# Token embedding, gated convolutional state-space mixer and mixture-of-experts feed-forward layer

A Trainium2 kernel in raw Bass, and a series of changes to it. Each change is traced through the code, then its result is given.

The kernel runs one instruction block per engine and orders them with explicit semaphores. A first phase pipelines four groups of 1024 tokens: it gathers embedding rows, projects, normalizes and projects again, then applies a short convolution and a SiLU. The state-space part is then a pair of matmuls per channel with Toeplitz matrices, 16 channels to a step for 16 steps. The sync queue loads these matrices into a ring of ten slots, two transfers per load, and refills a slot once `ssm_done` shows that the tensor engine has finished with it. A last loop over eight token residues does the output projection, a second normalization and the shared and per-residue experts, while the sync queue brings stored rows back and writes results out.

## The inputs

The reference program's inputs, by name, type and shape:

~~~text
x: int32 [32, 128]
L0_tok_emb0: float32 [5000, 256]
L0_tok_emb1: float32 [10000, 64]
L0_tok_emb2: float32 [10000, 16]
L0_tok_emb3: float32 [7000, 4]
L0_tok_proj0: float32 [256, 256]
L0_tok_proj1: float32 [256, 64]
L0_tok_proj2: float32 [256, 16]
L0_tok_proj3: float32 [256, 4]
L0_attn_w1_w: float32 [256, 256]
L0_attn_w1_b: float32 [256]
L0_attn_v1_w: float32 [256, 256]
L0_attn_v1_b: float32 [256]
L0_attn_w2_w: float32 [256, 256]
L0_attn_w2_b: float32 [256]
L0_attn_conv_w: float32 [256, 1, 3]
L0_attn_A: float32 [256, 16]
L0_attn_B_ssm: float32 [256, 16]
L0_attn_C_ssm: float32 [256, 16]
L0_attn_D_ssm: float32 [256]
L0_ffn_t_emb: float32 [4, 256]
L0_ffn_sw1: float32 [256, 512]
L0_ffn_sb1: float32 [512]
L0_ffn_sw3: float32 [256, 512]
L0_ffn_sb3: float32 [512]
L0_ffn_sw2: float32 [512, 256]
L0_ffn_sb2: float32 [256]
L0_ffn_w1: float32 [8, 256, 256]
L0_ffn_b1: float32 [8, 256]
L0_ffn_w2: float32 [8, 256, 256]
L0_ffn_b2: float32 [8, 256]
~~~

## The kernel

This version passes the check below. Parts that the changes do not touch are left out, as marked.

~~~python
from contextlib import ExitStack
import concourse.bass as bass
from concourse import mybir
F32 = mybir.dt.float32
F32R = mybir.dt.float32r
F16 = mybir.dt.float16
I32 = mybir.dt.int32
ALU = mybir.AluOpType
ACT = mybir.ActivationFunctionType
AX_X = mybir.AxisListType.X
P = 128
BATCH, SEQ, D = 32, 128, 256
VOCAB = 32000
CAT = 384
KC = CAT // P
HALVES = D // P
RES = 8
GROUPS = BATCH * SEQ // (P * RES)
GTOK = P * RES
BLK = 512
STATES = 16
HS = 512
HR = 256
UNITS = 8
EMB_SCALE = float(D) ** 0.5
EPS = 1e-5
CH = 16
NQ = D // CH
TRIGHT, TLEFT = 4, 6
TRING = TRIGHT + TLEFT
YLEN = 256
PAIRS = CH // 2
HALF = SEQ // 2
C_W1B, C_V1B, C_CONV = 0, 2, 4
C_A, C_B, C_C, C_D = 10, 42, 74, 106
C_SB1, C_SB3, C_B1 = 108, 112, 116
NSMALL = 132
OLD, SHARED, NEW = range(3)
PLAN = [(OLD, 0, 0), (OLD, 1, 1), (SHARED, 0, 2), (SHARED, 1, 0), (SHARED, 2, 2), (SHARED, 3, 0), (NEW, 0, 2), (NEW, 1, 3)]
LEAD = 5
X1, V = range(2)
PROJ = [(X1, 0), (X1, 1), (V, 0), (X1, 2), (V, 1), (X1, 3), (V, 2), (V, 3)]
X1_AT = [PROJ.index((X1, g)) for g in range(4)]
def slot_of(r):
    return 3 * r % RES
def tower(nc, ids, table, small, rows, w_a, w_b, w_e, kernel_rows, h_rows, out):
    ctx = ExitStack()
    with ctx:
        _tower(nc, ctx, ids, table, small, rows, w_a, w_b, w_e, kernel_rows, h_rows, out)
def _tower(nc, ctx, ids, table, small, rows, w_a, w_b, w_e, kernel_rows, h_rows, out):
    def sem(name):
        return ctx.enter_context(nc.semaphore(name))
    def sb(stack, name, shape, dt, side):
        return stack.enter_context(nc.sbuf_tensor(name, shape, dt, side=side))
    R, L = "right", "left"
# ... lines 56 to 112 left out
    mem_row = ExitStack()
    first_row = sb(mem_row, "first_row", [P, 1, D], F32, L)
    mem_row.close()
    ex1_lo = sb(ctx, "ex1_lo", [P, 2, BLK], F32R, L)
# ... lines 117 to 130 left out
    ps = [ctx.enter_context(nc.psum_tensor(f"ps{i}", [P, BLK], F32)) for i in range(8)]
    CATP, EMBP, HNP, XP, MM = ps[0:2], ps[2:4], ps[4], ps[5], ps[6:8]
# ... lines 133 to 135 left out
    rows_in = sem("rows_in")
    first_row_in = sem("first_row_in")
    ident_step = sem("ident_step")
    half_set = sem("half_set")
# ... lines 140 to 146 left out
    k_pool = sem("k_pool")
    k_out = sem("k_out")
    bias_scaled = sem("bias_scaled")
    bias_step = sem("bias_step")
    cat_zero = sem("cat_zero")
    mask_step = sem("mask_step")
    gathered = [sem(f"gathered{r}") for r in range(RES)]
    cat_tr = sem("cat_tr")
    catT_hi_done = sem("catT_hi_done")
    catT_lo_done = sem("catT_lo_done")
    emb_done = sem("emb_done")
    h_done = sem("h_done")
    h_stored = [sem(f"h_stored{s}") for s in range(4)]
    stats_done = sem("stats_done")
    aggr_done = sem("aggr_done")
    eps_done = sem("eps_done")
    rstd_done = sem("rstd_done")
    shift_done = sem("shift_done")
    hn_first = sem("hn_first")
    hn_done = sem("hn_done")
    hn_turned = sem("hn_turned")
    hnT_hi_done = sem("hnT_hi_done")
    hnT_lo_done = sem("hnT_lo_done")
    mm_done = sem("mm_done")
    mm_evac = sem("mm_evac")
    mid_done = sem("mid_done")
    conv_left = sem("conv_left")
    conv_done = sem("conv_done")
    sil_done = sem("sil_done")
    x_turned = sem("x_turned")
    x_hi_done = sem("x_hi_done")
    x_lo_done = sem("x_lo_done")
    toep_in = [sem(f"toep_in{s}") for s in range(TRING)]
    ssm_done = sem("ssm_done")
    y_low = sem("y_low")
    y_done = sem("y_done")
    yt_filled = sem("yt_filled")
    z_done = sem("z_done")
    piece_sem = [sem(f"piece_in{n}") for n in range(9)]
    w_hi_done = sem("w_hi_done")
    w_lo_done = [sem("w_lo_dve"), sem("w_lo_pool")]
    ex_in = [sem(f"ex_in{s}") for s in range(2)]
    ex_hi_done = sem("ex_hi_done")
    ex_done = sem("ex_done")
    h_back = [sem(f"h_back{s}") for s in range(2)]
    h_biased = sem("h_biased")
    zc_hi_done = sem("zc_hi_done")
    zc_lo_done = sem("zc_lo_done")
    w2_done = sem("w2_done")
    h2_done = sem("h2_done")
    stats2_done = sem("stats2_done")
    aggr2_done = sem("aggr2_done")
    eps2_done = sem("eps2_done")
    rstd2_done = sem("rstd2_done")
    h2n_done = sem("h2n_done")
    h2_biased = sem("h2_biased")
    tr2_done = sem("tr2_done")
    h2nT_hi_done = sem("h2nT_hi_done")
    h2nT_lo_done = sem("h2nT_lo_done")
    up_done = sem("up_done")
    act_done = sem("act_done")
    gated = sem("gated")
    hid_hi_done = sem("hid_hi_done")
    hid_lo_done = sem("hid_lo_done")
    l2_done = sem("l2_done")
    l2_half_done = sem("l2_half_done")
    o_done = sem("o_done")
    stored = [sem(f"stored{s}") for s in range(2)]
    def f32(ap):
        return ap.bitcast(F32)
    def need(eng, signal, count, passed=None, value=1):
        if isinstance(count, int):
            if count > 0:
                eng.wait_ge(signal, count)
            return
        if passed is not None:
            eng.compute_val(count)
            eng.wait_ge(passed, value)
        eng.wait_ge(signal, count)
    def phase_a(i):
        def there(back):
            return 0 <= i - back < GROUPS if isinstance(i, int) else True
        out_ = []
        def add(name, back, index):
            if there(back):
                out_.append((name, i - back if back else i, index))
        def behind(name, r, lag, positions=range(RES)):
            at = (r - 3 - lag) % RES
            if at in positions:
                add(name, 1 if r >= 3 + lag else 2, positions.index(at))
        for r in range(RES):
            add("cat", 0, r)
            behind("out", r, 1)
            back, pair = (0, r - 3) if r >= 3 else (1, RES - 2)
            first_group = isinstance(i, int) and i == back
            def add_norm():
                if r % 2:
                    add("norm", back, pair)
                    add("norm", back, pair + 1)
# ... lines 246 to 262 left out
            add("mm", 2, 5 + r) if r < 3 else add("mm", 1, r - 3)
        return out_
    def need_hn(eng, i, r):
        if isinstance(i, int) and i <= 0:
            if i == 0:
                eng.wait_ge(hn_first, r + 1)
        else:
            need(eng, hn_done, RES * (i - 1) + r + 1)
    def run_phase_a(eng, tasks):
        def body(i):
            for name, group, index in phase_a(i):
                if name in tasks:
                    tasks[name](group, index)
        body(0)
        body(1)
        with eng.Fori(2, GROUPS) as i:
            body(i)
        body(GROUPS)
        body(GROUPS + 1)
    K_FIRST = 1 + 2 * 5 + 1
    BIAS_STEPS = 1 + 2 * RES
    def hn_bank():
        return HNP[:, :].rearrange("c (r h p) -> c h p r", r=2, h=HALVES)
    def hnT_at(t, i, pair):
        v = t[:, bass.ds(i & 1, 1), :, :].rearrange("c o h (p r) -> c (o h) p r", r=RES)
        return v[:, :, :, 2 * pair:2 * pair + 2]
    def x_bank():
        return XP[:, :].rearrange("u (b c) -> u c b", b=4)
    def x_at(t, i, u):
        k, half = u // 2, u % 2
        return t[:, half * P:(half + 1) * P, bass.ds(8 * i + 4 * k, 4)]
    def toep(q):
        slot = q % TRING
        return toep_r[:, slot, :, :, :, :] if slot < TRIGHT else toep_l[:, slot - TRIGHT, :, :, :, :]
    def y_part(q, bank, w):
        v = ps[2 * (q % 2) + bank][:, :].rearrange("t (c w b) -> t b w c", w=2, b=BATCH)
        return v[:, :, w, :]
    def y_at(q, bank):
        first = q * CH + bank * CH // 2
        return y_sb[:, :, first:first + CH // 2]
    def yt_bank(u):
        return ps[4 * (1 - u // 8) + u % 4]
    def tr2_bank(e, g):
        bank = ps[5 if isinstance(e, int) and e == 0 and g % 2 else 7]
        return bank[:, 0:D].rearrange("c (h p) -> c h p", h=HALVES)
    def w2_bank(e, g):
        return ps[(4, 5, 6, 3)[g] if isinstance(e, int) and e == 0 else 6]
    def z_cols(e, g):
        r = (3 * e) & (RES - 1)
        v = v_sb[:, :, g * GTOK:(g + 1) * GTOK].rearrange("c h (p r) -> c h r p", r=RES)
        return v[:, :, bass.ds(r, 1), :].rearrange("c h o p -> c h (o p)")
    free = o_sb[:, :, :, :].rearrange("p a g c -> p (a g c)")
    raws = [raw_w2, stage[:, 2:4, :], stage[:, 0, :], stage[:, 1, :]] + [free[:, n * BLK:(n + 1) * BLK] for n in range(4)]
    raws += [stage[:, 2:4, :]]
    his = [w2_hi[:, :, :].rearrange("p k n -> p (k n)"), ex1_hi[:, :, :]] + [sw_hi[:, n, :] for n in range(6)]
    los = [w2_lo[:, :, :].rearrange("p k n -> p (k n)"), ex1_lo[:, :, :]] + [sw_lo[:, n, :] for n in range(6)]
    his, los = his + [ex0_hi[:, :, :]], los + [ex0_lo[:, :, :]]
    sources = [w_b[:, 0, :], w_e[RES - 1]] + [w_b[:, n, :] for n in range(1, 7)] + [w_e[0]]
    LO_BY = (1, 1, 0, 0, 0, 0, 0, 0, 1)
    PIECES = [(raws[n], his[n], los[n], piece_sem[n], 16, LO_BY[n], LO_BY[:n + 1].count(LO_BY[n]), sources[n])
              for n in range(9)]
    block = ctx.enter_context(nc.Block())
    @block.sync
    def _(sp):
        sp.dma_start(x_ids[:, :, :], ids.rearrange("(g p r) -> p g r", p=P, r=RES)).then_inc(ids_in, 16)
        sp.dma_start(vec[:, :], small).then_inc(vec_in, 16)
        sp.dma_start(raw_a[:, 0:KC * D], w_a[:, 0:KC * D]).then_inc(wa_in, 16)
        def h_store(i, r):
            need(sp, h_done, RES * i + r + 1, ids_in, 16)
            sp.dma_start(h_rows[slot_of(r), :, bass.ds(i, 1), :].rearrange("p o c -> p (o c)"),
                         h_ring[:, r % 4, :]).then_inc(h_stored[r % 4], 16)
        def h_load(e, par):
            sp.dma_start(h_in[:, par, :, :],
                         h_rows[bass.ds(e, 1), :, :, :].rearrange("o p g c -> (o p) g c")).then_inc(h_back[par], 16)
        def toep_part(q, h, t):
            src = bass.AP(kernel_rows.tensor, q * PAIRS * 2 * YLEN + 2 * (h * HALF + t),
                          [[2, HALF], [2 * YLEN, PAIRS], [1, 2 * (SEQ - t)]])
            dst = toep(q)[h::2, :, t:, :, :].rearrange("p j t c w -> p j (t c w)").bitcast(F32)
            sp.dma_start(dst, src).then_inc(toep_in[q % TRING], 16)
        def toep_load(q):
            toep_part(q, 0, HALF if q >= TRING else 0)
            toep_part(q, 1, 0)
        def piece_in(n):
            raw, _, _, signal, _, _, _, src = PIECES[n]
            sp.dma_start(raw, src).then_inc(signal, 16)
        for r in range(RES):
            h_store(0, r)
            if r == 0:
                sp.dma_start(raw_a[:, KC * D:], w_a[:, KC * D:]).then_inc(wa_in, 16)
                piece_in(0)
        sp.dma_start(bias_row[:, 0:1, :], bass.AP(rows.tensor, D, [[0, P], [D, 1], [1, D]])).then_inc(rows_in, 16)
        sp.dma_start(bias_e[:, :, :], bass.AP(rows.tensor, 2 * D, [[0, P], [D, RES], [1, D]])).then_inc(rows_in, 16)
        for i in range(1, GROUPS - 1):
            for r in range(RES):
                h_store(i, r)
        last = GROUPS - 1
        h_store(last, 0)
        sp.wait_ge(k_out, 16)
        sp.wait_ge(wv_lo_done, 2)
        toep_load(0)
        toep_load(1)
        h_store(last, 1)
        toep_load(2)
        h_store(last, 2)
        sp.wait_ge(w_lo_done[1], 1)
        toep_load(3)
        h_store(last, 3)
        sp.wait_ge(cat_tr, RES * last + 6)
        toep_load(4)
        h_store(last, 4)
        h_store(last, 5)
        sp.wait_ge(emb_done, RES * last + 7)
        toep_load(5)
        h_store(last, 6)
        h_store(last, 7)
        toep_load(6)
        sp.wait_ge(hn_turned, 4 * GROUPS)
        for s in range(4):
            sp.wait_ge(h_stored[s], 16 * 2 * GROUPS)
        toep_load(7)
        sp.wait_ge(mm_done, 8 * last)
        toep_load(8)
        toep_load(9)
        for q in range(TRING, NQ):
            sp.wait_ge(ssm_done, 2 * (q - TRING + 1))
            toep_load(q)
            if q == TRING:
                sp.wait_ge(mm_done, 8 * GROUPS)
                sp.dma_start(first_row[:, :, :], bass.AP(rows.tensor, 0, [[0, P], [D, 1], [1, D]])).then_inc(first_row_in, 16)
        def store(e, par):
            need(sp, o_done, GROUPS * e + GROUPS, ids_in, 16)
            r = (3 * e) & (RES - 1)
            dst = out.rearrange("(g p r) c -> r p g c", p=P, r=RES)
            sp.dma_start(dst[bass.ds(r, 1), :, :, :].rearrange("o p g c -> (o p) g c"),
                         o_sb[:, par, :, :]).then_inc(stored[par], 16)
        def piece_used(n):
            sp.wait_ge(w_lo_done[PIECES[n][5]], PIECES[n][6])
        sp.wait_ge(ssm_done, 2 * (TRING - 3))
        h_load(0, 0)
        for n in range(1, 4):
            piece_in(n)
        sp.wait_ge(bias_step, BIAS_STEPS)
        sp.dma_start(w2_bias, bass.AP(rows.tensor, 0, [[0, P], [D, 1], [1, D]])).then_inc(rows_in, 16)
        sp.wait_ge(ssm_done, 2 * NQ)
        for n in range(4, 8):
            piece_in(n)
        h_load(1, 1)
        sp.wait_ge(w_lo_done[1], 2)
        piece_in(8)
        sp.wait_ge(h2_done, GROUPS)
        h_load(2, 0)
        store(0, 0)
        h_load(3, 1)
        with sp.Fori(0, 2) as i:
            store(2 * i + 1, 1)
            h_load(2 * i + 4, 0)
            store(2 * i + 2, 0)
            h_load(2 * i + 5, 1)
        store(RES - 3, 1)
        store(RES - 2, 0)
        dst = out.rearrange("(g p r) c -> r p g c", p=P, r=RES)[3 * (RES - 1) % RES]
        for g in range(GROUPS):
            sp.wait_ge(o_done, GROUPS * (RES - 1) + g + 1)
            sp.dma_start(dst[:, g, :], o_sb[:, 1, g, :]).then_inc(stored[1], 16)
        sp.wait_ge(stored[0], 16 * RES // 2)
        sp.wait_ge(stored[1], 16 * (RES // 2 - 1 + GROUPS))
    @block.gpsimd
    def _(pool):
        nc.gpsimd.memset(ident[:, :], 0.0).then_inc(ident_step, 1)
        nc.gpsimd.memset(zero[:, :], 0.0)
        nc.gpsimd.memset(minus_half[:, :], -0.5).then_inc(half_set, 1)
        nc.gpsimd.memset(x_pad[:, :, :, :], 0.0).then_inc(pad_zero, 1)
        nc.gpsimd.memset(k_row[:, :, :, :].rearrange("p n c w -> p (n c w)").bitcast(F32), 0.0).then_inc(row_zero, 1)
        def gather(i, r):
# ... lines 437 to 443 left out
            pool.indirect_dma_start(cat[:, r, :], None, table,
                                    bass.IndirectOffsetOnAxis(ap=x_ids[:, i, r:r + 1], axis=0),
                                    bounds_check=VOCAB - 1, oob_is_err=False).then_inc(gathered[r], 16)
        def power_pair(n, m):
            pool.wait_ge(eps_done, n // 2 + 1)
            nc.gpsimd.tensor_tensor(rstd[:, m:m + 2], rstd[:, m:m + 2], minus_half[:, :].broadcast_to([P, 2]),
                                    ALU.pow).then_inc(rstd_done, 2)
        def power_step(n, m, s_eps, s_rstd):
            need(pool, s_eps, n + 1, half_set)
            nc.gpsimd.tensor_tensor(rstd[:, m:m + 1], rstd[:, m:m + 1], minus_half[:, :], ALU.pow).then_inc(s_rstd, 1)
        k_steps = 0
        def k_link(ins):
            nonlocal k_steps
            k_steps += 1
            ins.then_inc(k_pool, 1)
        def double(k, first, n_states):
            n = 1 << k
            at = slice(first, first + n_states)
            by = abar[:, k, at].rearrange("p (s o) -> p s o", o=1).broadcast_to([P, n_states, n])
            k_link(nc.gpsimd.tensor_tensor(power[:, at, n:2 * n], power[:, at, 0:n], by, ALU.mult))
        def fold(half, first, width, keep):
            at = half * STATES + first
            k_link(nc.gpsimd.tensor_tensor(power[:, at:at + width, :], power[:, at:at + width, :],
                                           power[:, at + keep:at + keep + width, :], ALU.add))
# ... lines 468 to 496 left out
        def piece_lo(n):
            src, hi, lo, _, _, _, _, _ = PIECES[n]
            pool.wait_ge(w_hi_done, n + 1)
            nc.gpsimd.tensor_tensor(lo, src, f32(hi), ALU.subtract).then_inc(w_lo_done[1], 1)
        def wv_part(m):
            pool.wait_ge(wa_hi, 2)
            nc.gpsimd.tensor_tensor(wv_lo[:, m, :, :].rearrange("p k n -> p (k n)"),
                                    raw_a[:, (KC + 2 * m) * D:(KC + 2 * m + 2) * D],
                                    f32(wv_hi[:, m, :, :].rearrange("p k n -> p (k n)")),
                                    ALU.subtract).then_inc(wv_lo_done, 1)
# ... lines 507 to 532 left out
        def link(ins):
            nonlocal steps
            steps += 1
            ins.then_inc(bias_step, 1)
            pool.wait_ge(bias_step, steps)
# ... lines 538 to 545 left out
        def expert_in(n, par):
            x = (n + (RES - 1)) & (RES - 1)
            pool.dma_start(stage[:, 2 * par:2 * par + 2, :],
                           w_e[bass.ds(x, 1), :, :, :].rearrange("o p k n -> (o p) k n")).then_inc(ex_in[par], 16)
        def expert_split(n, par, times):
            to = 1 - par
            need(pool, ex_in[par], 16 * times - 16, half_set)
            nc.gpsimd.tensor_copy(ex_hi[to][:, :, :], stage[:, 2 * par:2 * par + 2, :]).then_inc(ex_hi_done, 1)
            need(pool, ex_hi_done, n - 1, half_set)
            nc.gpsimd.tensor_tensor(ex_lo[to][:, :, :], stage[:, 2 * par:2 * par + 2, :], f32(ex_hi[to][:, :, :]),
                                    ALU.subtract).then_inc(ex_done, 1)
            need(pool, ex_done, n - 1, half_set)
        def mixer_lo(e, g):
            need(pool, zc_hi_done, GROUPS * e + g + 1, half_set)
            nc.gpsimd.tensor_tensor(zc_lo[:, g, :, :], z_cols(e, g), f32(zc_hi[:, g, :, :]),
                                    ALU.subtract).then_inc(zc_lo_done, 1)
        def mixer_bias(e, par, g):
            need(pool, h2n_done, GROUPS * e + g + 1, half_set)
            at = h2_sb[:, par, g, :]
            nc.gpsimd.tensor_tensor(at, at, bias_e[:, bass.ds(e, 1), :].rearrange("p o c -> p (o c)"),
                                    ALU.add).then_inc(h2_biased, 1)
        def mixer_1():
# ... lines 568 to 594 left out
        def add_w2_bias(par, times, row=w2_bias):
            need(pool, h_back[par], 16 * times, half_set)
            at = h_in[:, par, :, :]
            nc.gpsimd.tensor_tensor(at, at, row[:, :, :].broadcast_to([P, GROUPS, D]), ALU.add).then_inc(h_biased, 1)
        def slot(e, par, times, load=True, bias=True):
            if isinstance(e, int) and e == 0:
                mixer_1()
            else:
                mixer(e + 1, 1 - par, times if bias else None)
            if load:
                expert_in(e + 3, 1 - par)
            need(pool, l2_done, UNITS * e + 2, half_set)
            expert_split(e + 2, par, times)
        pool.wait_ge(first_row_in, 16)
        add_w2_bias(0, 1, first_row)
        pool.wait_ge(h_biased, 1)
        piece_lo(1)
# ... lines 612 to 625 left out
    def _(act):
# ... lines 627 to 632 left out
        def piece_hi(n):
            src, hi, _, signal, count, _, _, _ = PIECES[n]
            act.wait_ge(signal, count)
            nc.scalar.copy(hi, src).then_inc(w_hi_done, 1)
        def cat_hi(i, r):
            n = RES * i + r
# ... lines 639 to 668 left out
        def hn_hi(i, pair):
            need(act, hn_turned, 4 * i + pair + 1)
            nc.scalar.copy(hnT_at(hnT_hi, i, pair), hn_bank()).then_inc(hnT_hi_done, 1)
        def x_hi_part(i, u, last_one=False):
            if isinstance(i, int) and i == GROUPS - 1 and u == 3 and not last_one:
                return
            need(act, x_turned, 4 * i + u + 1)
            nc.scalar.copy(x_at(x_hi, i, u), x_bank()).then_inc(x_hi_done, 1)
# ... lines 677 to 691 left out
        def silu(i, g):
            need(act, conv_done, 4 * i + g + 1)
            by_half = x_sil[:, g, :, :].rearrange("c b (k h) -> c b h k", h=2)
            mid = x_mid[:, g % 2, :, :].rearrange("c b (h k) -> c b h k", h=2)
            nc.scalar.activation(by_half[:, :, ::-1, ::-1], mid, ACT.Silu).then_inc(sil_done, 1)
# ... lines 697 to 706 left out
        def zc(e, g):
            n = GROUPS * e + g
            if isinstance(e, int) and e == 0:
                act.wait_ge(z_done, 8 + 2 * g + 2)
            need(act, w2_done, n - 3)
            nc.scalar.copy(zc_hi[:, g, :, :], z_cols(e, g)).then_inc(zc_hi_done, 1)
        def turn2_hi(e, par, g):
            need(act, tr2_done, GROUPS * e + g + 1)
            nc.scalar.copy(h2nT_hi[:, par, :, g * P:(g + 1) * P], tr2_bank(e, g)).then_inc(h2nT_hi_done, 1)
        def activate(e, n):
# ... lines 717 to 721 left out
            else:
                x = (e + (RES - 1)) & (RES - 1) if kind == OLD else e
                nc.scalar.activation(act_out[:, n % 4, :], ps[bank][:, :], ACT.Gelu,
                                     bias=vec[:, bass.ds(C_B1 + 2 * x + j, 1)]).then_inc(act_done, 1)
        def hidden_hi(e, n):
            kind, j, bank = PLAN[n]
            if kind == SHARED:
                need(act, gated, 4 * e + j + 1)
            else:
                need(act, act_done, UNITS * e + n + 1)
            nc.scalar.mul(hid_hi[:, n % 4, :], act_out[:, n % 4, :], 0.5 if kind == SHARED else 0.25).then_inc(hid_hi_done, 1)
# ... lines 733 to 762 left out
    def _(dve):
# ... lines 764 to 766 left out
        def link(ins):
            nonlocal steps
            steps += 1
            ins.then_inc(k_step, 1)
            dve.wait_ge(k_step, steps)
# ... lines 772 to 783 left out
        def square(k):
            link(nc.vector.tensor_tensor(abar[:, k + 1, :], abar[:, k, :], abar[:, k, :], ALU.mult))
        def double(k):
            n = 1 << k
            by = abar[:, k, :].rearrange("p (s o) -> p s o", o=1).broadcast_to([P, HALVES * STATES, n])
            link(nc.vector.tensor_tensor(power[:, :, n:2 * n], power[:, :, 0:n], by, ALU.mult))
            square(k)
        def last_square():
            square(5)
            assert steps == K_FIRST
# ... lines 794 to 799 left out
        def cat_lo(i, r):
            need(dve, catT_hi_done, RES * i + r + 1)
            nc.vector.tensor_tensor(catT_lo[:, r % 2, :, :].rearrange("p k n -> p (k n)"), CATP[r % 2][:, 0:CAT],
                                    f32(catT_hi[:, r % 2, :, :].rearrange("p k n -> p (k n)")),
                                    ALU.subtract).then_inc(catT_lo_done, 1)
            if isinstance(i, int) and RES * i + r in beside_cat:
                beside_cat[r]()
        def bn_stats(src, m, s_stats):
            nc.vector.bn_stats(stat[:, m, :], src).then_inc(s_stats, 1)
        def bn_aggr(n, m, s_stats, s_aggr):
            need(dve, s_stats, n + 1, pad_zero)
            nc.vector.bn_aggr(mv[:, m, :], stat[:, m, :]).then_inc(s_aggr, 1)
        def add_eps(n, m, s_aggr, s_eps):
            need(dve, s_aggr, n + 1)
            nc.vector.tensor_scalar(rstd[:, m:m + 1], mv[:, m, 1:2], EPS, None, ALU.add).then_inc(s_eps, 1)
        def normalize(n, src, dst, m, s_rstd, s_out):
            need(dve, s_rstd, n + 1)
            nc.vector.tensor_scalar(dst, src, mv[:, m, 0:1], rstd[:, m:m + 1], ALU.subtract, ALU.mult).then_inc(s_out, 1)
        def stats(i, r):
            n = RES * i + r
            need(dve, h_done, n + 1, pad_zero)
            bn_stats(h_ring[:, r % 4, :], r % 4, stats_done)
        def aggr(i, r):
            bn_aggr(RES * i + r, r % 4, stats_done, aggr_done)
        def eps(i, r):
            m = r % 4
            need(dve, aggr_done, RES * i + r + 2)
            nc.vector.tensor_scalar(rstd[:, m:m + 2], mv[:, m:m + 2, 1], EPS, None, ALU.add).then_inc(eps_done, 1)
        def norm(i, r):
            n = RES * i + r
            m = r % 4
            if isinstance(i, int) and i == 0:
                dve.wait_ge(rstd_done, n + 1)
                nc.vector.scalar_tensor_tensor(shift[:, m:m + 1], mv[:, m, 0:1], -1.0, rstd[:, m:m + 1], ALU.mult,
                                               ALU.mult).then_inc(shift_done, 1)
            else:
                normalize(n, h_ring[:, m, :], hn[:, m, :], m, rstd_done, hn_done)
        def hn_lo(i, pair):
            need(dve, hnT_hi_done, 4 * i + pair + 1)
            nc.vector.tensor_tensor(hnT_at(hnT_lo, i, pair), hn_bank(), f32(hnT_at(hnT_hi, i, pair)),
                                    ALU.subtract).then_inc(hnT_lo_done, 1)
        def x_lo_part(i, u, last_one=False):
            if isinstance(i, int) and i == GROUPS - 1 and u == 3 and not last_one:
                return
            need(dve, x_hi_done, 4 * i + u + 1)
            nc.vector.tensor_tensor(x_at(x_lo, i, u), x_bank(), x_at(x_hi, i, u), ALU.subtract).then_inc(x_lo_done, 1)
        def conv_before(i, g):
            c = C_CONV + 3 * (g % 2)
            need(dve, mm_evac, 8 * i + X1_AT[g] + 1)
            nc.vector.scalar_tensor_tensor(x_mid[:, g % 2, :, :], x_pad[:, g % 2, :, 0:SEQ], vec[:, c:c + 1],
                                           x_mid[:, g % 2, :, :], ALU.mult, ALU.add).then_inc(conv_left, 1)
        def conv_after(i, g):
            c = C_CONV + 3 * (g % 2)
            need(dve, conv_left, 4 * i + g + 1)
            nc.vector.scalar_tensor_tensor(x_mid[:, g % 2, :, :], x_pad[:, g % 2, :, 2:SEQ + 2], vec[:, c + 2:c + 3],
                                           x_mid[:, g % 2, :, :], ALU.mult, ALU.add).then_inc(conv_done, 1)
        run_phase_a(dve, {"cat": cat_lo, "stats": stats, "norm": norm, "aggr": aggr, "conv_left": conv_before, "eps": eps,
                            "conv_right": conv_after, "hn": hn_lo, "x": x_lo_part})
        def piece_lo(n):
            src, hi, lo, _, _, _, _, _ = PIECES[n]
            dve.wait_ge(w_hi_done, n + 1)
            nc.vector.tensor_tensor(lo, src, f32(hi), ALU.subtract).then_inc(w_lo_done[0], 1)
        def z_part(u):
            half, k = u // 8, u % 8
            dve.wait_ge(yt_filled, u + 1)
            at = v_sb[:, half, k * BLK:(k + 1) * BLK]
            nc.vector.tensor_tensor(at, yt_bank(u)[:, :], at, ALU.mult).then_inc(z_done, 1)
        for q in range(NQ):
            for bank in range(2):
                dve.wait_ge(y_low, 2 * q + bank + 1)
                nc.vector.tensor_tensor(y_at(q, bank), y_part(q, bank, 0), y_at(q, bank), ALU.add).then_inc(y_done, 1)
            if q == 1:
                x_lo_part(GROUPS - 1, 3, last_one=True)
            if q > NQ // 2:
                z_part(q - NQ // 2 - 1)
        z_part(NQ // 2 - 1)
        def mixer_out(e, par, g):
            n = GROUPS * e + g
# ... lines 878 to 885 left out
        def mixer_stats(e, g):
            n = GROUPS * e + g
            bn_aggr(n, g, stats2_done, aggr2_done)
            add_eps(n, g, aggr2_done, eps2_done)
        def mixer_norm(e, par, g):
            normalize(GROUPS * e + g, h2_sb[:, par, g, :], h2n[:, g, :], g, rstd2_done, h2n_done)
        def turn2_lo(e, par, g):
            need(dve, h2nT_hi_done, GROUPS * e + g + 1)
            nc.vector.tensor_tensor(h2nT_lo[:, par, :, g * P:(g + 1) * P], tr2_bank(e, g),
                                    f32(h2nT_hi[:, par, :, g * P:(g + 1) * P]), ALU.subtract).then_inc(h2nT_lo_done, 1)
        def gate(e, n):
            kind, j, bank = PLAN[n]
            if kind == SHARED:
                need(dve, act_done, UNITS * e + n + 1)
                nc.vector.scalar_tensor_tensor(act_out[:, n % 4, :], ps[bank + 1][:, :], vec[:, C_SB3 + j:C_SB3 + j + 1],
                                               act_out[:, n % 4, :], ALU.add, ALU.mult).then_inc(gated, 1)
        def hidden_lo(e, n):
            kind, j, bank = PLAN[n]
            need(dve, hid_hi_done, UNITS * e + n + 1)
            nc.vector.scalar_tensor_tensor(hid_lo[:, n % 4, :], act_out[:, n % 4, :], 0.5 if kind == SHARED else 0.25,
                                           f32(hid_hi[:, n % 4, :]), ALU.mult, ALU.subtract).then_inc(hid_lo_done, 1)
        def finish(e, par, times):
            last_slot = isinstance(e, int) and e == RES - 1
            if last_slot:
                dve.wait_ge(l2_half_done, 1)
# ... lines 911 to 914 left out
            for g in range(GROUPS):
                if last_slot and g == 2:
                    dve.wait_ge(l2_done, UNITS * RES)
                nc.vector.tensor_tensor(o_sb[:, par, g, :], ps[4 + g // 2][:, (g % 2) * D:(g % 2 + 1) * D],
                                        h2_sb[:, par, g, :], ALU.add).then_inc(o_done, 1)
        def slot(e, par, ahead, before, times=0):
# ... lines 921 to 955 left out
        finish(RES - 1, 1, 16 * 3)
    @block.tensor
    def _(pe):
        def three(out_, hi, lo, rhs_hi, rhs_lo, start, stop, shared_bank=False):
            kw = {"skip_group_check": True} if shared_bank else {}
            nc.tensor.matmul(out_, hi, rhs_hi, start=start, stop=False, **kw)
            nc.tensor.matmul(out_, hi, rhs_lo, start=False, stop=False, **kw)
            return nc.tensor.matmul(out_, lo, rhs_hi, start=False, stop=stop, **kw)
        def cat_turn(i, r):
            need(pe, gathered[r], 16 * (i + 1))
            need(pe, catT_lo_done, RES * i + r - 1)
            for k in range(KC):
                last = nc.tensor.transpose(CATP[r % 2][:, k * P:(k + 1) * P], cat[:, r, k * P:(k + 1) * P], ident[:, :])
            last.then_inc(cat_tr, 1)
        def embed(i, r):
            n = RES * i + r
            need(pe, catT_lo_done, n + 1)
            need(pe, h_done, n - 1)
            if isinstance(i, int) and n == 0:
                pe.wait_ge(wa_lo, 1)
            for k in range(KC):
# ... lines 977 to 979 left out
        def hn_turn(i, pair):
            need_hn(pe, i, 2 * pair + 1)
            need(pe, hnT_lo_done, 4 * i + pair)
            for r in range(2):
                for half in range(HALVES):
                    at = (r * HALVES + half) * P
                    last = nc.tensor.transpose(HNP[:, at:at + P], hn[:, (2 * pair + r) % 4, half * P:(half + 1) * P],
                                               ident[:, :])
            last.then_inc(hn_turned, 1)
        def x_turn(i, u, last_one=False):
            if isinstance(i, int) and i == GROUPS - 1 and u == 3 and not last_one:
                return
            need(pe, sil_done, 4 * i + u + 1)
            need(pe, x_lo_done, 4 * i + u)
            for b in range(4):
                last = nc.tensor.transpose(XP[:, b * P:(b + 1) * P], x_sil[:, u, b, :], ident[:, :])
            last.then_inc(x_turned, 1)
        def project(i, at):
            which, g = PROJ[at]
            k, half = g // 2, g % 2
            need(pe, hnT_lo_done, 4 * i + 4)
            need(pe, mm_evac, 8 * i + at - 1)
            if isinstance(i, int) and i == 0 and at == 0:
                pe.wait_ge(wv_lo_done, 2)
            for kk in range(HALVES):
                x_parts = [t[:, bass.ds(i & 1, 1), kk, k * BLK:(k + 1) * BLK].rearrange("p o n -> p (o n)")
                           for t in (hnT_hi, hnT_lo)]
                last = three(MM[at % 2][:, :], wv_hi[:, which, kk, half * P:(half + 1) * P],
                             wv_lo[:, which, kk, half * P:(half + 1) * P], *x_parts, kk == 0, kk == HALVES - 1)
            last.then_inc(mm_done, 1)
        pe.wait_ge(ident_step, 2)
        run_phase_a(pe, {"cat": cat_turn, "emb": embed, "hn": hn_turn, "x": x_turn, "mm": project})
        def y_turn(u):
            half, k = u // 8, u % 8
            if k >= 4:
                pe.wait_ge(z_done, u - 3)
            for b in range(4):
                last = nc.tensor.transpose(yt_bank(u)[:, b * P:(b + 1) * P],
                                           y_sb[:, 4 * k + b, half * P:(half + 1) * P], ident[:, :])
            last.then_inc(yt_filled, 1)
        pe.wait_ge(x_lo_done, 15)
        pe.wait_ge(h_done, RES * GROUPS)
        for q in range(NQ):
            loads = q // TRING
            pe.wait_ge(toep_in[q % TRING], 32 * (1 + loads))
            for j in range(CH):
                c = q * CH + j
                bank, k = j // (CH // 2), j % (CH // 2)
                if k == 0 and q >= 2:
                    pe.wait_ge(y_done, 2 * (q - 2) + bank + 1)
                at = ps[2 * (q % 2) + bank][:, k * 2 * BATCH:(k + 1) * 2 * BATCH]
                t_hi, t_lo = toep(q)[:, j // 2, :, j % 2, 0], toep(q)[:, j // 2, :, j % 2, 1]
                nc.tensor.matmul(at, t_hi, x_sb[:, c, :, :].rearrange("u w b -> u (w b)"), start=True, stop=False,
                                 skip_group_check=True)
                last = nc.tensor.matmul(at[:, 0:BATCH], t_lo, x_hi[:, c, :], start=False, stop=True,
                                        skip_group_check=True)
                if k == CH // 2 - 1:
                    last.then_inc(ssm_done, 1)
            if q == 0:
                x_turn(GROUPS - 1, 3, last_one=True)
            if q == NQ // 2 - 1:
                pe.wait_ge(x_lo_done, 16)
            if q >= NQ // 2:
                if q == NQ // 2:
                    pe.wait_ge(y_done, NQ)
                y_turn(q - NQ // 2)
        def keep_awake(times):
            for _ in range(times):
                nc.tensor.matmul(ps[2][:, :], w2_hi[:, 0, 0:P], w2_hi[:, :, :], start=True, stop=True)
        def mixer_mm(e, g):
            n = GROUPS * e + g
            need(pe, zc_lo_done, n + 1)
            if not isinstance(e, int) or e:
                need(pe, h2_done, n)
            for k in range(HALVES):
                last = three(w2_bank(e, g)[:, 0:D], zc_hi[:, g, k, :], zc_lo[:, g, k, :],
                             w2_hi[:, k, :], w2_lo[:, k, :], k == 0, k == HALVES - 1)
            last.then_inc(w2_done, 1)
        def mixer_turn(e, g):
            n = GROUPS * e + g
            need(pe, h2n_done, n + 1)
            if isinstance(e, int) and e == 0:
                need(pe, h2nT_lo_done, g - 1)
                need(pe, h2_done, 2)
            else:
                need(pe, h2nT_lo_done, n)
            for half in range(HALVES):
                last = nc.tensor.transpose(tr2_bank(e, g)[:, half, :], h2n[:, g, half * P:(half + 1) * P],
                                           ident[:, :])
            last.then_inc(tr2_done, 1)
        def free_banks(e, n):
            acts, gates = {0: (0, None), 1: (None, 0), 2: (0, None), 3: (2, None), 4: (3, 1), 5: (4, 2), 6: (5, None),
                           7: (None, 3)}[n]
            if acts is not None:
                need(pe, act_done, UNITS * e + acts)
            if gates is not None:
                need(pe, gated, 4 * e + gates)
        def hidden(e, par, n):
# ... lines 1078 to 1081 left out
            for which in range(2 if kind == SHARED else 1):
                for k in range(HALVES):
# ... lines 1084 to 1086 left out
                    else:
                        m = par if kind == NEW else 1 - par
                        at = slice(k * HR + j * P, k * HR + (j + 1) * P)
                        w_hi, w_lo = ex_hi[m][:, 0, at], ex_lo[m][:, 0, at]
                    last = three(ps[bank + which][:, :], w_hi, w_lo, h2nT_hi[:, par, k, :], h2nT_lo[:, par, k, :],
                                 k == 0, k == HALVES - 1)
            last.then_inc(up_done, 1)
        def second(e, par, n):
            kind, j, bank = PLAN[n]
            need(pe, hid_lo_done, UNITS * e + n + 1)
            if n == 0:
                need(pe, o_done, GROUPS * e)
            if n == 2 and isinstance(e, int) and e == 0:
                pe.wait_ge(w_lo_done[0], LO_BY.count(0))
            if kind == SHARED:
# ... lines 1102 to 1106 left out
            for g in range(GROUPS):
                last = three(ps[4 + g // 2][:, (g % 2) * D:(g % 2 + 1) * D], hid_hi[:, n % 4, g * P:(g + 1) * P],
                             hid_lo[:, n % 4, g * P:(g + 1) * P], w_hi, w_lo, n == 0 and g % 2 == 0, n == UNITS - 1,
                             shared_bank=True)
                if isinstance(e, int) and e == RES - 1 and n == UNITS - 1 and g == 1:
                    last.then_inc(l2_half_done, 1)
            last.then_inc(l2_done, 1)
        def slot(e, par, ahead, before):
            need(pe, h2nT_lo_done, GROUPS * e + GROUPS)
            first_use = {0: (1, 2), 2: (0, 4), 6: (1, 3)} if isinstance(e, int) and e == 0 else {}
            for n in range(UNITS):
                if n in first_use:
# ... lines 1119 to 1126 left out
                if ahead and 1 <= n <= 4:
                    mixer_mm(e + 1, n - 1)
        pe.wait_ge(y_done, 2 * NQ)
        for u in range(8, 16):
            y_turn(u)
# ... lines 1132 to 1144 left out
def kernel(**inputs):
# ... lines 1146 to 1150 left out
    def tiles(w):
        k, n = w.shape
        return np.ascontiguousarray(w.reshape(k // P, P, n).transpose(1, 0, 2).reshape(P, -1))
    def cols(v):
        v = v.reshape(-1, P, v.size // v.shape[0] if v.ndim > 1 else 1)
        return v.transpose(1, 0, 2).reshape(P, -1)
    def pairs(v):
        return v.reshape(P, -1)
    table = np.zeros((VOCAB, CAT), np.float32)
    proj = np.zeros((CAT, D), np.float32)
# ... lines 1161 to 1166 left out
    small = np.concatenate([cols(a["L0_attn_w1_b"]), cols(a["L0_attn_v1_b"]), cols(a["L0_attn_conv_w"].reshape(D, 3)),
                            pairs(a["L0_attn_A"]), pairs(a["L0_attn_B_ssm"]), pairs(a["L0_attn_C_ssm"]),
                            pairs(a["L0_attn_D_ssm"]), cols(a["L0_ffn_sb1"]), cols(a["L0_ffn_sb3"]),
                            cols(a["L0_ffn_b1"].reshape(-1))], axis=1)
    rows = np.concatenate([a["L0_attn_w2_b"], a["L0_ffn_sb2"], a["L0_ffn_b2"].reshape(-1)])
    w_a = np.concatenate([tiles(proj), tiles(a["L0_attn_w1_w"].T), tiles(a["L0_attn_v1_w"].T)], axis=1)
    w_b = np.concatenate([tiles(a["L0_attn_w2_w"].T), tiles(a["L0_ffn_sw1"]), tiles(a["L0_ffn_sw3"]),
                          tiles(a["L0_ffn_sw2"])], axis=1).reshape(P, 7, BLK)
    w_e = np.stack([np.stack([tiles(a["L0_ffn_w1"][e]), tiles(a["L0_ffn_w2"][e])], axis=1) for e in range(RES)])
    arrays = {"ids": a["x"].reshape(-1), "table": table, "small": small, "rows": rows, "w_a": w_a, "w_b": w_b, "w_e": w_e}
    arrays = {k: np.ascontiguousarray(v) for k, v in arrays.items()}
    nc = bacc.Bacc("TRN2", target_bir_lowering=False, num_devices=1)
    args = [nc.dram_tensor(f"{k}_dram", v.shape, mb.dt.from_np(v.dtype), kind="ExternalInput").ap()
            for k, v in arrays.items()]
    scratch = nc.dram_tensor("kernel_rows_dram", (P, 2 * YLEN), F32, kind="Internal").ap()
    h_rows = nc.dram_tensor("h_rows_dram", (RES, P, GROUPS, D), F32, kind="Internal").ap()
    out = nc.dram_tensor("out_dram", (BATCH * SEQ, D), F32, kind="ExternalOutput").ap()
    tower(nc, *args, scratch, h_rows, out)
    r = run(nc, [{f"{k}_dram": v for k, v in arrays.items()}], core_ids=[0])
    return r.results[0]["out_dram"].reshape(BATCH, SEQ, D)
~~~

## The check

Each version is built for the chip and then run in the instruction-level simulator with its race detector on. The run must end, and the outputs must be finite and agree with the reference within bounds. A version can fail by a data race (a PSUM bank conflict among them), a semaphore race, a deadlock, NaN or inf, wrong values, a read of memory that it has not written, or a refusal by the build. The simulator fills memory that was never written with NaN and refuses most reads of bytes that still belong to an earlier tile.

## Change 1, to the kernel above

~~~diff
--- before.py
+++ after.py
@@ -177,6 +177,7 @@
     x_hi_done = sem("x_hi_done")
     x_lo_done = sem("x_lo_done")
     toep_in = [sem(f"toep_in{s}") for s in range(TRING)]
+    early_half_in = [sem(f"early_half_in{q}") for q in range(NQ - TRING)]
     ssm_done = sem("ssm_done")
     y_low = sem("y_low")
     y_done = sem("y_done")
@@ -338,9 +339,11 @@
             src = bass.AP(kernel_rows.tensor, q * PAIRS * 2 * YLEN + 2 * (h * HALF + t),
                           [[2, HALF], [2 * YLEN, PAIRS], [1, 2 * (SEQ - t)]])
             dst = toep(q)[h::2, :, t:, :, :].rearrange("p j t c w -> p j (t c w)").bitcast(F32)
-            sp.dma_start(dst, src).then_inc(toep_in[q % TRING], 16)
+            sp.dma_start(dst, src).then_inc(early_half_in[q - TRING] if q >= TRING and h == 0 else toep_in[q % TRING], 16)
         def toep_load(q):
             toep_part(q, 0, HALF if q >= TRING else 0)
+            if q > TRING:
+                sp.wait_ge(early_half_in[q - 1 - TRING], 16)
             toep_part(q, 1, 0)
         def piece_in(n):
             raw, _, _, signal, _, _, _, src = PIECES[n]
@@ -385,6 +388,8 @@
         toep_load(9)
         for q in range(TRING, NQ):
             sp.wait_ge(ssm_done, 2 * (q - TRING + 1))
+            if q >= TRING + 2:
+                sp.wait_ge(toep_in[(q - 2) % TRING], 48)
             toep_load(q)
             if q == TRING:
                 sp.wait_ge(mm_done, 8 * GROUPS)
@@ -398,9 +403,14 @@
         def piece_used(n):
             sp.wait_ge(w_lo_done[PIECES[n][5]], PIECES[n][6])
         sp.wait_ge(ssm_done, 2 * (TRING - 3))
+        sp.wait_ge(toep_in[(NQ - 2) % TRING], 48)
         h_load(0, 0)
-        for n in range(1, 4):
-            piece_in(n)
+        sp.wait_ge(toep_in[(NQ - 1) % TRING], 48)
+        piece_in(1)
+        sp.wait_ge(h_back[0], 16)
+        piece_in(2)
+        sp.wait_ge(piece_sem[1], 16)
+        piece_in(3)
         sp.wait_ge(bias_step, BIAS_STEPS)
         sp.dma_start(w2_bias, bass.AP(rows.tensor, 0, [[0, P], [D, 1], [1, D]])).then_inc(rows_in, 16)
         sp.wait_ge(ssm_done, 2 * NQ)
@@ -1020,8 +1030,11 @@
         pe.wait_ge(x_lo_done, 15)
         pe.wait_ge(h_done, RES * GROUPS)
         for q in range(NQ):
-            loads = q // TRING
-            pe.wait_ge(toep_in[q % TRING], 32 * (1 + loads))
+            if q < TRING:
+                pe.wait_ge(toep_in[q], 32)
+            else:
+                pe.wait_ge(early_half_in[q - TRING], 16)
+                pe.wait_ge(toep_in[q % TRING], 48)
             for j in range(CH):
                 c = q * CH + j
                 bank, k = j // (CH // 2), j % (CH // 2)
~~~

The early half of each reload now signals its own `early_half_in` semaphore, the tensor engine waits on both semaphores, and the sync queue gains waits among the reloads, `h_load(0, 0)` and the pieces. Two things are to be checked: whether each wait for 48 on `toep_in` and 16 on `early_half_in` is reached only by the transfers it guards, and whether the sync queue's added waits form no cycle with other engines.

For loads 10 to 15, `toep_part` sends the `h == 0` half to `early_half_in[q - TRING]`, one semaphore per load and one transfer each, so 16 there is that whole transfer. `toep_in[0]` to `toep_in[5]` get 32 from the first load and 16 from the reload's other half, 48 in all. The reload is issued only after `sp.wait_ge(ssm_done, 2 * (q - TRING + 1))`, which the tensor engine signals after its own `pe.wait_ge(toep_in[q], 32)`. Each of 32, 48 and 16 is therefore reached by one set of transfers.

In the sync queue, `early_half_in[q - 1 - TRING]` concerns load `q - 1`, `toep_in[(q - 2) % TRING]` load `q - 2`, and the two waits after the loop loads 14 and 15. `h_back[0]` at 16 is `h_load(0, 0)` alone, since `h_load(2, 0)` comes later, and `piece_sem[1]` is `piece_in(1)`. All were issued earlier on this queue, and the Trainium skill's page on DMA says that DMA engines do not wait on semaphores. No added wait on the sync queue needs a compute engine, so none closes a cycle.

Verdict: it passes the check.

Result: the version passed the check.

## Change 2, to the kernel above

~~~diff
--- before.py
+++ after.py
@@ -398,9 +398,14 @@
         def piece_used(n):
             sp.wait_ge(w_lo_done[PIECES[n][5]], PIECES[n][6])
         sp.wait_ge(ssm_done, 2 * (TRING - 3))
+        sp.wait_ge(toep_in[(NQ - 2) % TRING], 64)
         h_load(0, 0)
-        for n in range(1, 4):
-            piece_in(n)
+        sp.wait_ge(toep_in[(NQ - 1) % TRING], 64)
+        piece_in(1)
+        sp.wait_ge(h_back[0], 16)
+        piece_in(2)
+        sp.wait_ge(piece_sem[1], 16)
+        piece_in(3)
         sp.wait_ge(bias_step, BIAS_STEPS)
         sp.dma_start(w2_bias, bass.AP(rows.tensor, 0, [[0, P], [D, 1], [1, D]])).then_inc(rows_in, 16)
         sp.wait_ge(ssm_done, 2 * NQ)
~~~

The sync queue now waits for the last two Toeplitz loads at 64 on their `toep_in` semaphores, and for `h_back[0]` and `piece_sem[1]`, while issuing `h_load(0, 0)` and pieces 1 to 3. Two things are to be checked: whether 64 is the full count of both halves of both loads in each slot, and whether each added wait depends only on transfers already issued.

`(NQ - 2) % TRING` is 4 and `(NQ - 1) % TRING` is 5. Slot 4 is filled by loads 4 and 14, slot 5 by loads 5 and 15. Each load is two `toep_part` transfers with `.then_inc(toep_in[q % TRING], 16)`, so each slot receives four times 16, which is 64. `range(TRING, NQ)` ends at 15, so no third load adds to either. The value 64 therefore means that all four transfers have landed, and no smaller set of transfers reaches it.

The loop that issues loads 14 and 15 ends before both of these waits on the same queue. `sp.wait_ge(h_back[0], 16)` follows `h_load(0, 0)`, the only transfer on `h_back[0]` issued so far, because `h_load(2, 0)` stands behind `sp.wait_ge(h2_done, GROUPS)`. `sp.wait_ge(piece_sem[1], 16)` follows `piece_in(1)`, and each piece has its own semaphore. A transfer once issued lands without help from any compute engine, so each wait ends, and pieces 2 and 3 and the rest of the queue still go out in the same order.

Verdict: it passes the check.

Result: the version passed the check.

## Change 3, on top of change 1

~~~diff
--- before.py
+++ after.py
@@ -307,7 +307,7 @@
         bank = ps[5 if isinstance(e, int) and e == 0 and g % 2 else 7]
         return bank[:, 0:D].rearrange("c (h p) -> c h p", h=HALVES)
     def w2_bank(e, g):
-        return ps[(4, 5, 6, 3)[g] if isinstance(e, int) and e == 0 else 6]
+        return ps[(4, 5, 6, 4)[g] if isinstance(e, int) and e == 0 else 6]
     def z_cols(e, g):
         r = (3 * e) & (RES - 1)
         v = v_sb[:, :, g * GTOK:(g + 1) * GTOK].rearrange("c h (p r) -> c h r p", r=RES)
@@ -339,11 +339,9 @@
             src = bass.AP(kernel_rows.tensor, q * PAIRS * 2 * YLEN + 2 * (h * HALF + t),
                           [[2, HALF], [2 * YLEN, PAIRS], [1, 2 * (SEQ - t)]])
             dst = toep(q)[h::2, :, t:, :, :].rearrange("p j t c w -> p j (t c w)").bitcast(F32)
-            sp.dma_start(dst, src).then_inc(early_half_in[q - TRING] if q >= TRING and h == 0 else toep_in[q % TRING], 16)
+            sp.dma_start(dst, src).then_inc(toep_in[q % TRING], 16)
         def toep_load(q):
             toep_part(q, 0, HALF if q >= TRING else 0)
-            if q > TRING:
-                sp.wait_ge(early_half_in[q - 1 - TRING], 16)
             toep_part(q, 1, 0)
         def piece_in(n):
             raw, _, _, signal, _, _, _, src = PIECES[n]
@@ -388,12 +386,7 @@
         toep_load(9)
         for q in range(TRING, NQ):
             sp.wait_ge(ssm_done, 2 * (q - TRING + 1))
-            if q >= TRING + 2:
-                sp.wait_ge(toep_in[(q - 2) % TRING], 48)
             toep_load(q)
-            if q == TRING:
-                sp.wait_ge(mm_done, 8 * GROUPS)
-                sp.dma_start(first_row[:, :, :], bass.AP(rows.tensor, 0, [[0, P], [D, 1], [1, D]])).then_inc(first_row_in, 16)
         def store(e, par):
             need(sp, o_done, GROUPS * e + GROUPS, ids_in, 16)
             r = (3 * e) & (RES - 1)
~~~

The change moves the last first-expert entry of `w2_bank` to `ps[4]`, returns both Toeplitz halves to `toep_in`, drops three sync-queue waits and removes the `first_row` DMA. Two things are to be checked: whether `ps[4]` has been read for `g` 0 before `mixer_mm` writes it for `g` 3, and whether every count waited for on `early_half_in` and `first_row_in` is reached.

`w2_bank` now gives `ps[4]` to `g` 0 and `g` 3, and for `e` 0 `mixer_mm` skips `need(pe, h2_done, n)`. The tensor engine does not get that far: at step 10 it meets `pe.wait_ge(early_half_in[q - TRING], 16)`, whose only increment this diff removes from `toep_part`. The diff also removes the DMA that carries `.then_inc(first_row_in, 16)`, while `pool.wait_ge(first_row_in, 16)` stays. Neither count is reached.

These stalls become a deadlock only when nothing can move, and the sync queue still moves. Its loop needs `ssm_done` at 12 and the next wait 14, which steps 0 to 6 supply. It then meets `sp.wait_ge(toep_in[(NQ - 2) % TRING], 48)`, on slot 4. Load 4 left 32 there. Load 14 has issued both halves, and each now adds 16 to `toep_in[4]`, towards 64.

The Trainium skill's page on DMA states that transfers from one issuing engine need not complete in issue order. Either half can bring 32 to 48, so the wait stands for neither: a semaphore race.

Verdict: it fails with a semaphore race.

Result: the version failed with a semaphore race.

~~~text
SemaphoreRace: SP (I-174) waits for semaphore $160 toep_in4 >= 48, which can be met by SP (I-167) (incremented it to 48) and also by SP (I-168) (incremented it to 64): on hardware the wait may pass after either.
~~~

## Change 4, to the kernel above

~~~diff
--- before.py
+++ after.py
@@ -385,6 +385,8 @@
         toep_load(9)
         for q in range(TRING, NQ):
             sp.wait_ge(ssm_done, 2 * (q - TRING + 1))
+            if q >= TRING + 2:
+                sp.wait_ge(toep_in[(q - 2) % TRING], 64)
             toep_load(q)
             if q == TRING:
                 sp.wait_ge(mm_done, 8 * GROUPS)
~~~

Before each `toep_load(q)` with `q >= TRING + 2`, the sync queue now also waits for `toep_in[(q - 2) % TRING]` to reach 64. Two things are to be checked: whether 64 is the count that slot holds exactly when both halves of both its loads have landed, and whether the wait can be met without any transfer that the sync queue issues only after it.

The new wait runs for `q` 12 to 15 and names slots 0 to 3. Slot 0 is filled by loads 0 and 10, slot 1 by 1 and 11, slot 2 by 2 and 12, slot 3 by 3 and 13. Each load is two `toep_part` transfers, each with `.then_inc(toep_in[q % TRING], 16)`, so a slot receives 64 in all. The next load of slot 0 would be `q` 20, past `NQ` at 16, so nothing raises the count further. The value 64 needs all four transfers, and it is the same count that the tensor engine takes from `32 * (1 + loads)` at `loads` 1.

The wait in pass `q` concerns load `q - 2`, whose two halves were issued by `toep_load` two passes before on this same queue. Once issued they land without any engine's help, so the wait needs nothing that stands after it. The preceding `sp.wait_ge(ssm_done, 2 * (q - TRING + 1))` asks for step `q - TRING`, whose load came from the first ten. `toep_load(q)` is only delayed, and the tensor engine still receives each load.

Verdict: it passes the check.

Result: the version passed the check.
